# Hand-over from the first feed-forward layer to the rotary attention: Vector-engine order of the early query projection

A Trainium2 kernel in raw Bass, reviewed for correctness before it was run.

## The reference

~~~python
import numpy as np
import jax
import jax.numpy as jnp
def _softmax(x, axis=-1):
    return jax.nn.softmax(x, axis=axis)
def _gelu(x):
    return jax.nn.gelu(x, approximate=True)
def _silu(x):
    return jax.nn.silu(x)
def _sigmoid(x):
    return jax.nn.sigmoid(x)
def _layernorm(x, axis=-1, eps=1e-05):
    m = jnp.mean(x, axis=axis, keepdims=True)
    v = jnp.var(x, axis=axis, keepdims=True)
    return (x - m) / jnp.sqrt(v + eps)
def _scatter_add(tgt, idx, src, axis=0):
    return tgt.at[idx].add(src)
def _segment_sum(src, seg, n):
    return jax.ops.segment_sum(src, seg, n)
kernel_name = 'mk_hybrid_d1_jaxref_r8_5693bb'
def setup_inputs(seed: int=0):
    np.random.seed(seed)
    _w = jnp.asarray
    def _L0_attn_a_setup():
        import jax, jax.numpy as jnp
        import numpy as np
        NUM_HEADS = 16
        FOCUS_FACTOR = 1.6
        HEAD_REGION = {0: 0, 1: 1, 2: 2}
        def _region_multipliers(seq_len: int, num_heads: int, factor: float) -> jnp.ndarray:
            first_end = max(1, seq_len // 3)
            second_end = max(first_end + 1, 2 * seq_len // 3)
            pos = jnp.arange(seq_len)
            regions = [pos < first_end, (pos >= first_end) & (pos < second_end), pos >= second_end]
            mult = np.ones((num_heads, seq_len), dtype=np.float32)
            mult = jnp.asarray(mult)
            for h, r in HEAD_REGION.items():
                if h < num_heads:
                    mult = mult.at[h].set(1.0 + (factor - 1.0) * regions[r].astype(jnp.float32))
            return mult
        key = jax.random.key(seed)
        k1, k2, k3, k4, k5 = jax.random.split(key, 5)
        B, S, D = (2, 256, 128)
        return {'hidden_states': jax.random.normal(k1, (B, S, D), dtype=jnp.float32), 'c_attn_w': jax.random.normal(k2, (D, 3 * D), dtype=jnp.float32) * 0.02, 'c_attn_b': jax.random.normal(k3, (3 * D,), dtype=jnp.float32) * 0.02, 'c_proj_w': jax.random.normal(k4, (D, D), dtype=jnp.float32) * 0.02, 'c_proj_b': jax.random.normal(k5, (D,), dtype=jnp.float32) * 0.02}
    _L0_attn_a_in = _L0_attn_a_setup()
    def _L0_attn_b_setup():
        import jax, jax.numpy as jnp
        import numpy as np
        HIDDEN = 128
        N_HEADS = 16
        D_HEAD = HIDDEN // N_HEADS
        def _rope(q, k):
            B, H, N, d = q.shape
            inv_freq = 1.0 / 10000.0 ** (jnp.arange(0, d, 2, dtype=jnp.float32) / d)
            pos = jnp.arange(N, dtype=jnp.float32)
            thetas = pos[:, None] * inv_freq[None, :]
            cos, sin = (jnp.cos(thetas), jnp.sin(thetas))
            def rot(x):
                xp = x.reshape(B, H, N, d // 2, 2)
                xx, xy = (xp[..., 0], xp[..., 1])
                rx = xx * cos - xy * sin
                ry = xx * sin + xy * cos
                return jnp.stack([rx, ry], axis=-1).reshape(B, H, N, d)
            return (rot(q), rot(k))
        key = jax.random.key(seed)
        ks = jax.random.split(key, 9)
        B, N, Hd = (4, 256, HIDDEN)
        s = 1.0 / np.sqrt(Hd)
        return {'x': jax.random.normal(ks[0], (B, N, Hd), jnp.float32), 'Wq': jax.random.normal(ks[1], (Hd, Hd), jnp.float32) * s, 'bq': jax.random.normal(ks[2], (Hd,), jnp.float32) * 0.02, 'Wk': jax.random.normal(ks[3], (Hd, Hd), jnp.float32) * s, 'bk': jax.random.normal(ks[4], (Hd,), jnp.float32) * 0.02, 'Wv': jax.random.normal(ks[5], (Hd, Hd), jnp.float32) * s, 'bv': jax.random.normal(ks[6], (Hd,), jnp.float32) * 0.02, 'Wo': jax.random.normal(ks[7], (Hd, Hd), jnp.float32) * s, 'bo': jax.random.normal(ks[8], (Hd,), jnp.float32) * 0.02}
    _L0_attn_b_in = _L0_attn_b_setup()
    def _L0_ffn_setup():
        import jax, jax.numpy as jnp
        import numpy as np
        D_IN, D_HID = (128, 512)
        def _ternary(key, shape):
            return jax.random.randint(key, shape, -1, 2).astype(jnp.float32)
        def _tlin(x, w, s):
            return jnp.einsum('bsi,oi->bso', x, w) * s
        key = jax.random.key(seed)
        ks = jax.random.split(key, 12)
        inv = lambda fan: 1.0 / np.sqrt(fan).astype(np.float32)
        return {'x': jax.random.normal(ks[0], (4, 256, D_IN), dtype=jnp.float32), 'w1_w': _ternary(ks[1], (D_HID, D_IN)), 'w1_s': jax.random.uniform(ks[2], (D_HID,), dtype=jnp.float32) * inv(D_IN), 'w2_w': _ternary(ks[3], (D_HID, D_IN)), 'w2_s': jax.random.uniform(ks[4], (D_HID,), dtype=jnp.float32) * inv(D_IN), 'h1_w': _ternary(ks[5], (D_HID, D_HID)), 'h1_s': jax.random.uniform(ks[6], (D_HID,), dtype=jnp.float32) * inv(D_HID), 'h2_w': _ternary(ks[7], (D_HID, D_HID)), 'h2_s': jax.random.uniform(ks[8], (D_HID,), dtype=jnp.float32) * inv(D_HID), 'w3_w': _ternary(ks[9], (D_IN, D_HID)), 'w3_s': jax.random.uniform(ks[10], (D_IN,), dtype=jnp.float32) * inv(D_HID)}
    _L0_ffn_in = _L0_ffn_setup()
    _d = {'L0_attn_a_hidden_states': _L0_attn_a_in['hidden_states'], 'L0_attn_a_c_attn_w': _L0_attn_a_in['c_attn_w'], 'L0_attn_a_c_attn_b': _L0_attn_a_in['c_attn_b'], 'L0_attn_a_c_proj_w': _L0_attn_a_in['c_proj_w'], 'L0_attn_a_c_proj_b': _L0_attn_a_in['c_proj_b'], 'L0_attn_b_Wq': _L0_attn_b_in['Wq'], 'L0_attn_b_bq': _L0_attn_b_in['bq'], 'L0_attn_b_Wk': _L0_attn_b_in['Wk'], 'L0_attn_b_bk': _L0_attn_b_in['bk'], 'L0_attn_b_Wv': _L0_attn_b_in['Wv'], 'L0_attn_b_bv': _L0_attn_b_in['bv'], 'L0_attn_b_Wo': _L0_attn_b_in['Wo'], 'L0_attn_b_bo': _L0_attn_b_in['bo'], 'L0_ffn_w1_w': _L0_ffn_in['w1_w'], 'L0_ffn_w1_s': _L0_ffn_in['w1_s'], 'L0_ffn_w2_w': _L0_ffn_in['w2_w'], 'L0_ffn_w2_s': _L0_ffn_in['w2_s'], 'L0_ffn_h1_w': _L0_ffn_in['h1_w'], 'L0_ffn_h1_s': _L0_ffn_in['h1_s'], 'L0_ffn_h2_w': _L0_ffn_in['h2_w'], 'L0_ffn_h2_s': _L0_ffn_in['h2_s'], 'L0_ffn_w3_w': _L0_ffn_in['w3_w'], 'L0_ffn_w3_s': _L0_ffn_in['w3_s']}
    _x0 = _d['L0_attn_a_hidden_states']
    _d['L0_attn_a_hidden_states'] = jax.random.normal(jax.random.fold_in(jax.random.key(seed), 1), (16, 512, 128), dtype=_x0.dtype)
    del _x0
    return _d
def reference(L0_attn_a_hidden_states, L0_attn_a_c_attn_w, L0_attn_a_c_attn_b, L0_attn_a_c_proj_w, L0_attn_a_c_proj_b, L0_attn_b_Wq, L0_attn_b_bq, L0_attn_b_Wk, L0_attn_b_bk, L0_attn_b_Wv, L0_attn_b_bv, L0_attn_b_Wo, L0_attn_b_bo, L0_ffn_w1_w, L0_ffn_w1_s, L0_ffn_w2_w, L0_ffn_w2_s, L0_ffn_h1_w, L0_ffn_h1_s, L0_ffn_h2_w, L0_ffn_h2_s, L0_ffn_w3_w, L0_ffn_w3_s):
    def _L0_attn_a_ref(hidden_states, c_attn_w, c_attn_b, c_proj_w, c_proj_b):
        import jax, jax.numpy as jnp
        import numpy as np
        NUM_HEADS = 16
        FOCUS_FACTOR = 1.6
        HEAD_REGION = {0: 0, 1: 1, 2: 2}
        def _region_multipliers(seq_len: int, num_heads: int, factor: float) -> jnp.ndarray:
            first_end = max(1, seq_len // 3)
            second_end = max(first_end + 1, 2 * seq_len // 3)
            pos = jnp.arange(seq_len)
            regions = [pos < first_end, (pos >= first_end) & (pos < second_end), pos >= second_end]
            mult = np.ones((num_heads, seq_len), dtype=np.float32)
            mult = jnp.asarray(mult)
            for h, r in HEAD_REGION.items():
                if h < num_heads:
                    mult = mult.at[h].set(1.0 + (factor - 1.0) * regions[r].astype(jnp.float32))
            return mult
        B, S, D = hidden_states.shape
        H = NUM_HEADS
        hd = D // H
        qkv = hidden_states @ c_attn_w + c_attn_b
        q, k, v = jnp.split(qkv, 3, axis=-1)
        def _reshape(x):
            return x.reshape(B, S, H, hd).transpose(0, 2, 1, 3)
        q, k, v = (_reshape(q), _reshape(k), _reshape(v))
        scores = jnp.einsum('bhqd,bhkd->bhqk', q, k) / jnp.sqrt(jnp.float32(hd))
        causal = jnp.tril(jnp.ones((S, S), dtype=bool))
        mask_value = jnp.finfo(scores.dtype).min
        scores = jnp.where(causal[None, None], scores, mask_value)
        attn = jax.nn.softmax(scores, axis=-1)
        mult = _region_multipliers(S, H, FOCUS_FACTOR)
        scaled = attn * mult[None, :, None, :]
        scaled = scaled / jnp.sum(scaled, axis=-1, keepdims=True)
        div_heads = jnp.zeros((H,), dtype=bool)
        for h in HEAD_REGION:
            if h < H:
                div_heads = div_heads.at[h].set(True)
        attn = jnp.where(div_heads[None, :, None, None], scaled, attn)
        out = jnp.einsum('bhqk,bhkd->bhqd', attn, v)
        out = out.transpose(0, 2, 1, 3).reshape(B, S, D)
        out = out @ c_proj_w + c_proj_b
        return out
    def _L0_attn_b_ref(x, Wq, bq, Wk, bk, Wv, bv, Wo, bo):
        import jax, jax.numpy as jnp
        import numpy as np
        HIDDEN = 128
        N_HEADS = 16
        D_HEAD = HIDDEN // N_HEADS
        def _rope(q, k):
            B, H, N, d = q.shape
            inv_freq = 1.0 / 10000.0 ** (jnp.arange(0, d, 2, dtype=jnp.float32) / d)
            pos = jnp.arange(N, dtype=jnp.float32)
            thetas = pos[:, None] * inv_freq[None, :]
            cos, sin = (jnp.cos(thetas), jnp.sin(thetas))
            def rot(x):
                xp = x.reshape(B, H, N, d // 2, 2)
                xx, xy = (xp[..., 0], xp[..., 1])
                rx = xx * cos - xy * sin
                ry = xx * sin + xy * cos
                return jnp.stack([rx, ry], axis=-1).reshape(B, H, N, d)
            return (rot(q), rot(k))
        B, N, _ = x.shape
        H, d = (N_HEADS, D_HEAD)
        q = (x @ Wq.T + bq).reshape(B, N, H, d).transpose(0, 2, 1, 3)
        k = (x @ Wk.T + bk).reshape(B, N, H, d).transpose(0, 2, 1, 3)
        v = (x @ Wv.T + bv).reshape(B, N, H, d).transpose(0, 2, 1, 3)
        q, k = _rope(q, k)
        scores = jnp.einsum('bhnd,bhmd->bhnm', q, k) / jnp.sqrt(jnp.asarray(d, x.dtype))
        attn = jax.nn.softmax(scores, axis=-1)
        out = jnp.einsum('bhnm,bhmd->bhnd', attn, v)
        out = out.transpose(0, 2, 1, 3).reshape(B, N, H * d)
        return out @ Wo.T + bo
    def _L0_ffn_ref(x, w1_w, w1_s, w2_w, w2_s, h1_w, h1_s, h2_w, h2_s, w3_w, w3_s):
        import jax, jax.numpy as jnp
        import numpy as np
        D_IN, D_HID = (128, 512)
        def _ternary(key, shape):
            return jax.random.randint(key, shape, -1, 2).astype(jnp.float32)
        def _tlin(x, w, s):
            return jnp.einsum('bsi,oi->bso', x, w) * s
        h = jax.nn.silu(_tlin(x, w1_w, w1_s)) * _tlin(x, w2_w, w2_s)
        h = jax.nn.gelu(_tlin(h, h1_w, h1_s), approximate=False)
        h = jax.nn.gelu(_tlin(h, h2_w, h2_s), approximate=False)
        return _tlin(h, w3_w, w3_s)
    x = L0_attn_a_hidden_states
    x = x + _L0_attn_a_ref(_layernorm(x, axis=-1), L0_attn_a_c_attn_w, L0_attn_a_c_attn_b, L0_attn_a_c_proj_w, L0_attn_a_c_proj_b)
    x = x + _L0_ffn_ref(_layernorm(x, axis=-1), L0_ffn_w1_w, L0_ffn_w1_s, L0_ffn_w2_w, L0_ffn_w2_s, L0_ffn_h1_w, L0_ffn_h1_s, L0_ffn_h2_w, L0_ffn_h2_s, L0_ffn_w3_w, L0_ffn_w3_s)
    x = x + _L0_attn_b_ref(_layernorm(x, axis=-1), L0_attn_b_Wq, L0_attn_b_bq, L0_attn_b_Wk, L0_attn_b_bk, L0_attn_b_Wv, L0_attn_b_bv, L0_attn_b_Wo, L0_attn_b_bo)
    x = x + _L0_ffn_ref(_layernorm(x, axis=-1), L0_ffn_w1_w, L0_ffn_w1_s, L0_ffn_w2_w, L0_ffn_w2_s, L0_ffn_h1_w, L0_ffn_h1_s, L0_ffn_h2_w, L0_ffn_h2_s, L0_ffn_w3_w, L0_ffn_w3_s)
    return x
_drawn_inputs = setup_inputs
def setup_inputs(seed=0):
    import zlib
    import numpy as np
    out = dict(_drawn_inputs(seed))
    spreads = {}
    factors = {}
    for name, (base, spread) in spreads.items():
        noise = np.random.default_rng([zlib.crc32(name.encode()), seed]).standard_normal(out[name].shape)
        drawn = base * np.exp(spread * noise) if base else spread * noise
        out[name] = jnp.asarray(drawn.astype(out[name].dtype))
    for name, factor in factors.items():
        out[name] = (out[name] * factor).astype(out[name].dtype)
    return out
~~~

## The kernel before

This version deadlocked:

~~~text
DeadlockException: Deadlock detected!
simulate(): machine quiescent with 11 timeline(s) still parked — deadlock:
  core 0 I-12145: parked on SemWait { wait: SyncWait { sync_type: semaphore, id: 122, ant_name: Some("f_l2_ps"), wait_mode: sem_ge_imm, wait_value: Some(60), wait_reg: None }, receive_overhead_ns: 4 }
  core 0 I-28352: parked on SemWait { wait: SyncWait { sync_type: semaphore, id: 242, ant_name: Some("b_q_main"), wait_mode: sem_ge_imm, wait_value: Some(1), wait_reg: None }, receive_overhead_ns: 12 }
  core 0 I-3460: parked on SemWait { wait: SyncWait { sync_type: semaphore, id: 124, ant_name: Some("f_h2_hi"), wait_mode: sem_ge_imm, wait_value: Some(60), wait_reg: None }, receive_overhead_ns: 35 }
  core 0 I-3462: parked on DeviceAcquire { device: Engine { engine: Pool, component: WAIT_STAGE }, role: OTHER, parts: DeviceParts { mask: 65535, mode: 0 } }
  core 0 I-6767: parked on SemWait { wait: SyncWait { sync_type: semaphore, id: 122, ant_name: Some("f_l2_ps"), wait_mode: sem_ge_imm, wait_value: Some(60), wait_reg: None }, receive_overhead_ns: 7 }
  core 0 I-6769: parked on DeviceAcquire { device: Engine { engine: DVE, component: WAIT_STAGE }, role: OTHER, parts: DeviceParts { mask: 65535, mode: 0 } }
  core 0 I-6771: parked on DeviceAcquire { device: Engine { engine: DVE, component: WAIT_STAGE }, role: OTHER, parts: DeviceParts { mask: 65535, mode: 0 } }
[cut]
~~~

Parts that the change does not touch are left out, as marked.

~~~python
from contextlib import ExitStack
from dataclasses import dataclass
from typing import Callable
import concourse.bass as bass
import numpy as np
from concourse import mybir
F32 = mybir.dt.float32
F32R = mybir.dt.float32r
I32 = mybir.dt.int32
BF16 = mybir.dt.bfloat16
ALU = mybir.AluOpType
ACT = mybir.ActivationFunctionType
AX = mybir.AxisListType
P = 128
B = 16
S = 512
D = 128
H = 16
HD = D // H
T = S // P
F = 512
FT = F // P
EPS = 1e-5
FOCUS = 1.6
FOCUS_HEADS = 3
SCALE = float(HD) ** -0.5
PAIRS = H // 2
HALF = PAIRS // 2
GROUPS = H // 4
TERMS = 6
KROWS = TERMS * HD
AUG = 2
SIDE = P // 2
MASKED = -1.0e30
SCORE_BANKS = 3
PROBS = 8
STACKS = 3
VALUES = 3
LOADS = 2 * 16
W_LOW_AT = ((0, 19), (1, 13), (1, 5), (1, 5), (1, 5))
X_AHEAD = 3
FLAG_STEP = 8
W_AT = {"a": 0, "b": F, "h1": 2 * F, "h2": 2 * F + FT * F, "out": 2 * F + 2 * FT * F}
W_COLS = W_AT["out"] + FT * D
W_PIECES = [("prob0", "h1", FT * F), ("prob1", "h2", FT * F), ("o_raw", "a", F), ("o_raw", "b", F), ("o_raw", "out", FT * D)]
# ... lines 46 to 61 left out
def buffers(nc, ctx):
    def sb(name, shape, dt=F32):
        return ctx.enter_context(nc.sbuf_tensor(name, shape, dt))
    def dram(name, shape, dt):
        return nc.dram_tensor(name, shape, dt, kind="Internal").ap()
# ... lines 67 to 80 left out
    m["ps_out"] = ctx.enter_context(nc.psum_tensor("ps_out", [P, 512], F32))
    m["ps_score"] = ctx.enter_context(nc.psum_tensor("ps_score", [P, SCORE_BANKS, 512], F32))
    m["ps_max"] = ctx.enter_context(nc.psum_tensor("ps_max", [P, 4, 512], F32))
# ... lines 84 to 114 left out
    with ExitStack() as under:
        def low(name, shape, dt=F32):
            return under.enter_context(nc.sbuf_tensor(name, shape, dt))
# ... lines 118 to 133 left out
def program(nc, a, out):
    with ExitStack() as ctx:
        m = buffers(nc, ctx)
        setup(nc, lambda name: ctx.enter_context(nc.semaphore(name)), m, a)
        own = []
        def sem(name):
            own.append(nc.alloc_semaphore(name=name))
# ... lines 141 to 245 left out
def norm_on_pool(pool, m, s, b, f):
    pool.wait_ge(s["moments"], count(2, b, 2))
    if f is not None and b == 0:
        pool.wait_ge(f["xT_ps"], B)
    wait(pool, s["xhat"], b)
# ... lines 251 to 269 left out
CAUSAL_AT = {"k": 3, "nm1": 1, "v": 5, "proj": 8, "xT": 9, "nm0": 13, "q": 13, "weigh": (4, 5, 6, 7, 7), "out": 8,
# ... lines 271 to 273 left out
ROTARY_AT = {"k": 3, "nm1": 3, "kr": 6, "v": 15, "proj": 14, "xT": 19, "nm0": 23, "q": 23, "qr": 27,
# ... lines 275 to 278 left out
class Plan:
    def __init__(self, causal):
# ... lines 281 to 304 left out
        self.steps = B + 4
        self.rotary = not causal
        self.scores = [[(2 * G + half, j, at, w) for half, j, at, w in pieces] for G in range(GROUPS) for pieces in per_group]
        self.diagonals = diagonals * GROUPS
# ... lines 309 to 324 left out
def attention(nc, sem, m, a, tag, causal, f):
    w = a[tag]
    rotary = not causal
    plan = Plan(causal)
    BEATS, BLOCKS, SLOT, AT = plan.beats, plan.blocks, plan.at, plan.at
    MAXES = BEATS
# ... lines 331 to 340 left out
    W_Q, W_K, W_V, W_QR, W_KR, W_O = range(6)
    EARLY = {"q": 2, "qr": 2, "k": 2, "kr": 2, "v": 1} if rotary else {}
    LOOP_END = B + 2
# ... lines 344 to 372 left out
    def turn_before(turns, banks, n, at):
        while True:
# ... lines 375 to 379 left out
            if turns[at] and on(n, turns[at][1]):
                name, lag, k = turns[at]
                if not early(name, n - lag):
                    return name, n - lag, k
    def act_bank_free(pe, n, name, k=0):
        before = turn_before(act_turns, SCORE_BANKS, n, act_at[name, k])
        if before is None:
            return
        name, b, k = before
# ... lines 389 to 394 left out
    def dve_banks_free(pe, n, name, k=0):
        before = turn_before(dve_turns, 2, n, dve_at[name, k])
        if before is None:
            return
        name, b, k = before
# ... lines 400 to 416 left out
    def sync_begin(sp, before):
        if before is not None:
            sp.wait_ge(before.s["proj"], B)
        sp.dma_start(m["weights"][:], w["w"].rearrange("n k m -> k n m")).then_inc(s["loads"], 16)
# ... lines 421 to 647 left out
    def statistics(dve, b):
        done = (f["resid"], b + 1) if rotary else (m["x_in"][b % X_AHEAD], 16 * (b // X_AHEAD + 1))
        norm_stats(dve, m, s, b, done)
    def project(dve, b, name, i):
        if b == 0:
            dve.wait_ge(s["loads"], 48 if rotary else 32)
        dve.wait_ge(s[f"{name}_ps"], b + 1)
        wait(dve, s["parts"], count(2, b, i - 1))
        bank = linear_bank(name, b)
        if not rotary:
            dve.tensor_scalar(m["qf"][:, i], bank, m["bias_col"][:, i:i + 1],
                              1.0 if i else SCALE, ALU.add, ALU.mult).then_inc(s[name], 1)
            return
        dve.scalar_tensor_tensor(out=m["qf"][:, i], in0=bank, scalar=m["bias_col"][:, i:i + 1],
                                 in1=m["rope"][:, 2 * i], op0=ALU.add, op1=ALU.mult).then_inc(s[f"{name}_main"], 1)
    def turn(dve, b, name, i):
        dve.wait_ge(s[f"{name}r_ps"], b + 1)
        wait(dve, s[name], b)
# ... lines 666 to 695 left out
    def vector(dve, n, lo=0, hi=BEATS):
        for i in range(lo, hi):
# ... lines 698 to 700 left out
            if on(n, -1):
                if i == AT["D_stats"]:
                    statistics(dve, n + 1)
                if i == AT["D_q"]:
                    project(dve, n + 1, "q", 0)
                if rotary and i == AT["D_qr"]:
                    turn(dve, n + 1, "q", 0)
            if on(n, 0):
                if i == AT["D_k"] and not early("k", n):
                    project(dve, n, "k", 1)
                if rotary and i == AT["D_kr"] and not early("kr", n):
                    turn(dve, n, "k", 1)
                if (n, i) == (0, AT["D_bias"]):
                    whole_bias(dve, m["ps_out"][:, 0:D])
# ... lines 715 to 755 left out
    def scalar(act, n, lo=0, hi=BEATS):
# ... lines 757 to 760 left out
        for i in range(lo, hi):
# ... lines 762 to 769 left out
            for lag, G in plan.out_due(i):
                if on(n, lag):
                    group_out(act, n - lag, G)
            if not on(n, 2):
                continue
            b = n - 2
# ... lines 776 to 841 left out
        else:
            pe.wait_ge(s["prob"], count(2 * BEATS, b, 2 * plan.reads[k] + 2))
        for j, out, w, where in products:
            for g in range(4):
                beat, lo = where[g // 2]
                last = pe.matmul(m["ps_out"][32 * g:32 * g + HD + 1, out:out + w],
                                 m["v_aug"][b % VALUES][:, j, 4 * G + g, :], prob(b, beat)[:, g % 2, lo:lo + w],
                                 start=(first and j == products[0][0]), stop=(out + w == S),
                                 skip_group_check=True)
        last.then_inc(s["pv"], 1)
    def turn_maxima(pe, n, b, h):
        pe.wait_ge(s["nm"], count(2, b, h + 1))
        act_bank_free(pe, n, f"nm{h}")
        for t in range(T):
            last = pe.transpose(act_bank(f"nm{h}")[0:16, P // 2 * t:P // 2 * (t + 1)].bitcast(BF16),
                                m["nm_parts"][:, t, h].rearrange("p a b c -> p (a b c)"), m["ident_b"][:])
        last.then_inc(s[f"nm_ps{h}"], 1)
    def turn_x(pe, n, b):
        pe.wait_ge(s["xhat"], b + 1)
        if rotary and b == 0:
            pe.wait_ge(f["xT"], B)
        elif rotary and b == 1:
            pe.wait_ge(s["bias"], 1)
        elif rotary and b == 2:
            pe.wait_ge(s["k_turn"], 2)
        else:
            act_bank_free(pe, n, "xT")
        for t in range(T):
            last = pe.transpose(act_bank("xT")[:, P * t:P * (t + 1)], m["xhat"][:, t, :], m["ident"][:])
        last.then_inc(s["xT_ps"], 1)
    def linear(pe, n, b, name, which, free=None):
        if b == 0:
            pe.wait_ge(s["loads"], 48 if rotary else 32)
        if free is None:
            dve_banks_free(pe, n, name)
        else:
            pe.wait_ge(*free)
        pe.wait_ge(s["xT"], b + 1)
        to = linear_bank(name, b)
        if name != "v":
            pe.matmul(to, m["weights"][:, which], m["xT"][:], start=True, stop=True).then_inc(s[f"{name}_ps"], 1)
            return
        for t in range(T):
            last = pe.matmul(to[:, P * t:P * (t + 1)], m["xT"][:, P * t:P * (t + 1)], m["weights"][:, W_V],
                             start=True, stop=True)
        last.then_inc(s["v_ps"], 1)
    def fill_linear(pe, b, name):
        before = {"q": ("xT", b + 1), "qr": ("q_main", b + 1), "k": ("q_turn", b + 1), "kr": ("k_main", b + 1),
                  "v": ("k_turn", b + 1)}[name]
        which = {"q": W_Q, "qr": W_QR, "k": W_K, "kr": W_KR, "v": W_V}[name]
        linear(pe, 0, b, name, which, (s[before[0]], before[1]))
    def bias_product(pe, bank):
        pe.wait_ge(s["v_bias_wide"], 1)
        if rotary:
            pe.wait_ge(s["v"], 1)
        pe.matmul(bank, m["v_bias_wide"][:], m["weights"][:, W_O], start=True, stop=True).then_inc(s["bias_ps"], 1)
    def output_product(pe, n, b):
        pe.wait_ge(s["oT"], b + 1)
        if n < LOOP_END:
            dve_banks_free(pe, n, "proj")
        else:
            pe.wait_ge(s["o_raw"], count(GROUPS, B))
            pe.wait_ge(s["resid"], b)
        for t in range(T):
            last = pe.matmul(proj_bank(b)[:, P * t:P * (t + 1)], m["oT"][:, P * t:P * (t + 1)],
                             m["weights"][:, W_O], start=True, stop=True)
        last.then_inc(s["proj"], 1)
    def misc_work(pe, n, i):
        if i == SLOT["nm1"] and on(n, 2):
            turn_maxima(pe, n, n - 2, 1)
        if i == SLOT["nm0"] and on(n, 1):
            turn_maxima(pe, n, n - 1, 0)
        if i == SLOT["proj"] and on(n, 4) and n < LOOP_END:
            output_product(pe, n, n - 4)
        if on(n, -1):
            if i == SLOT["xT"]:
                turn_x(pe, n, n + 1)
            if i == SLOT["q"]:
                linear(pe, n, n + 1, "q", W_Q)
            if rotary and i == SLOT["qr"]:
                linear(pe, n, n + 1, "qr", W_QR)
        if not on(n, 0):
            return
        if (n, i) == (0, 0):
            bias_product(pe, m["ps_out"][:, 0:D])
        if i == SLOT["k"] and not early("k", n):
            linear(pe, n, n, "k", W_K)
        if rotary and i == SLOT["kr"] and not early("kr", n):
            linear(pe, n, n, "kr", W_KR)
        if i == SLOT["v"]:
            linear(pe, n, n, "v", W_V)
    def tensor(pe, n, lo=0, hi=BEATS):
        for i in range(lo, hi):
            for part in AT["order"]:
                if part == "S" and on(n, 2):
                    scores(pe, n, i)
                if part == "M" and on(n, 1):
                    maxes(pe, n, i)
                for lag, k in plan.block_due(i):
                    if part == "W" and on(n, lag):
                        weigh(pe, n - lag, k)
                if part == "X":
                    misc_work(pe, n, i)
    own = dict(sync_begin=sync_begin, sync_fill=sync_fill, pool_begin=pool_begin, pool_fill=pool_fill, ones=ones,
               widen_bias=widen_bias, norm=norm, high=high, middle_low=middle_low, weighted=weighted,
               statistics=statistics, project=project, turn=turn, whole_bias=whole_bias, invert=invert,
               residual=residual, copy_xT=copy_xT, values=values, turn_x=turn_x, fill_linear=fill_linear,
               bias_product=bias_product, output_product=output_product)
    return Stage(s, plan, sync, pool_step, vector, scalar, tensor, own)
FFN_SEMS = ("halved", "flag_moved", "moments", "var", "rstd", "xhat", "xT_ps", "xT_hi",
            "xT", "a_ps", "b_ps", "tanh", "ut", "h1f", "h1_hi", "h1", "l2_ps", "h2f", "h2_hi", "h2", "l3_ps", "h3f",
            "h3_hi", "h3", "yT_ps", "yT", "y_ps", "resid", "stored")
def feed_forward(nc, m, a, out, s):
    xT, tanh, ut, h1f, hf, h, yT = m["ffn_xT"], m["tanh"], m["ut"], m["h1f"], m["hf"], m["h"], m["yT"]
    w_hi, w_lo = m["w_hi"], m["w_lo"]
    def has(l, b):
        return l * B <= b < (l + 1) * B
    def misc(b):
        return m["ps_b"][:, 1] if b % B == 0 else m["ps_misc"]
    def sync(sp):
        for b in range(B):
            sp.wait_ge(s["resid"], B + b + 1)
            sp.dma_start(out[b].rearrange("(t p) d -> p t d", p=P), m["x"][:, b]).then_inc(s["stored"], 16)
        sp.wait_ge(s["stored"], 16 * B)
    def low(pool, b, k, columns):
        for f in columns:
            pool.wait_ge(s[f"h{k}_hi"], count(FT, b, f + 1))
            pool.tensor_tensor(h[k][:, 1, f], hf[k][:, f % 2], h[k][:, 0, f], ALU.subtract).then_inc(s[f"h{k}"], 1)
    def pool_layer(pool, l, before, after):
        first, left = B * l, before.parts
        norm_rstd(pool, m, s, first)
        before.pool(pool, B + 1, 0, 6)
        norm_rstd(pool, m, s, first + 1)
        before.pool(pool, B + 1, 6)
        left["weighted"](pool, B - 2)
        for r in range(B):
            b = first + r
            if r + 2 < B:
                norm_rstd(pool, m, s, b + 2)
            if after is None or r < B - 2:
                low(pool, b, 2, range(FT))
                if r == 0:
                    left["weighted"](pool, B - 1)
                low(pool, b, 3, range(FT))
                if after is not None and r == B - 3:
                    after.parts["ones"](pool, (0,))
                    after.parts["widen_bias"](pool)
                    after.parts["norm"](pool, 0)
                continue
            fill = after.parts
            if r == B - 2:
                low(pool, b, 2, range(FT))
                fill["high"](pool, 0, "q", 0)
                low(pool, b, 3, range(0, 2))
                fill["middle_low"](pool, 0, 0)
                low(pool, b, 3, range(2, 4))
                fill["high"](pool, 0, "k", 1)
                fill["middle_low"](pool, 0, 1)
            if r == B - 1:
                low(pool, b, 2, range(FT))
                fill["norm"](pool, 1)
                low(pool, b, 3, range(FT))
                fill["pool_fill"](pool)
    def gated(dve, n, f):
        dve.wait_ge(s["tanh"], count(FT, n, f + 1))
        dve.scalar_tensor_tensor(out=ut[:, f % 2], in0=tanh[:, f % 2], scalar=1.0,
                                 in1=m["ps_a"][:, f % 2], op0=ALU.add, op1=ALU.mult).then_inc(s["ut"], 1)
        dve.wait_ge(s["ut"], count(FT, n, f + 1))
        dve.wait_ge(s["b_ps"], count(FT, n, f + 1))
        dve.scalar_tensor_tensor(out=h1f[:, f % 2], in0=m["ps_b"][:, f % 2],
                                 scalar=m["s_gate"][:, f:f + 1], in1=ut[:, f % 2],
                                 op0=ALU.mult, op1=ALU.mult).then_inc(s["h1f"], 1)
    def split(dve, n, f):
        dve.wait_ge(s["h1f"], count(FT, n, f + 1))
        if f == 0:
            wait(dve, s["l2_ps"], count(FT, n))
        dve.tensor_copy(h[1][:, 0, f], h1f[:, f % 2]).then_inc(s["h1_hi"], 1)
        dve.wait_ge(s["h1_hi"], count(FT, n, f + 1))
        dve.tensor_tensor(h[1][:, 1, f], h1f[:, f % 2], h[1][:, 0, f], ALU.subtract).then_inc(s["h1"], 1)
    def xT_low(dve, b):
        dve.wait_ge(s["xT_hi"], b + 1)
        dve.tensor_tensor(xT[:, 1], misc(b), xT[:, 0], ALU.subtract).then_inc(s["xT"], 1)
    def add_y(dve, b):
        dve.wait_ge(s["y_ps"], b + 1)
        dve.tensor_tensor(m["x"][:, b % B], m["ps_out"][:].rearrange("p (t d) -> p t d", t=T), m["x"][:, b % B], ALU.add)\
            .then_inc(s["resid"], 1)
    def vector_layer(dve, l, before, after):
        first, left = B * l, before.parts
        def normed(b):
            norm_stats(dve, m, s, b, (before.s["resid"], b % B + 1))
            norm_apply(dve, m, s, b)
        normed(first)
        norm_stats(dve, m, s, first + 1, (before.s["resid"], 2))
        before.vector(dve, B + 1)
        xT_low(dve, first)
        norm_apply(dve, m, s, first + 1)
        for r in range(-1, B - 1):
            b = first + r
            gated(dve, b + 1, 0)
            gated(dve, b + 1, 1)
            if r == -1:
                dve.wait_ge(before.s["pv"], count(before.plan.blocks, B))
            if 0 <= r < B - 2:
                normed(b + 2)
            split(dve, b + 1, 0)
            split(dve, b + 1, 1)
            if r == -1:
                left["invert"](dve, B - 1)
                left["residual"](dve, B - 2)
            if r == 0:
                left["residual"](dve, B - 1)
            if r > 0:
                add_y(dve, b - 1)
            if after is not None and r == B - 2:
                after.parts["project"](dve, 0, "q", 0)
                after.parts["turn"](dve, 0, "q", 0)
            gated(dve, b + 1, 2)
            split(dve, b + 1, 2)
            if after is not None and r == B - 2:
                after.parts["project"](dve, 0, "k", 1)
                after.parts["turn"](dve, 0, "k", 1)
            gated(dve, b + 1, 3)
            if r < B - 2:
                xT_low(dve, b + 2)
            split(dve, b + 1, 3)
            if after is not None and r == B - 3:
                after.parts["statistics"](dve, 0)
            if after is not None and r == B - 2:
                after.parts["whole_bias"](dve, m["ps_misc"][:, 0:D])
                after.parts["statistics"](dve, 1)
        add_y(dve, first + B - 2)
        if after is None:
            add_y(dve, first + B - 1)
            return
        fill = after.parts
        after.vector(dve, 1, 0, 8)
        fill["project"](dve, 1, "q", 0)
        after.vector(dve, 1, 8, 10)
        fill["turn"](dve, 1, "q", 0)
        after.vector(dve, 1, 10, 12)
        add_y(dve, first + B - 1)
        after.vector(dve, 1, 12, 14)
        fill["project"](dve, 1, "k", 1)
        after.vector(dve, 1, 14, 16)
        fill["turn"](dve, 1, "k", 1)
        after.vector(dve, 1, 16)
    def gelu(act, b, k, f, reader):
        act.wait_ge(s[f"l{k}_ps"], count(FT, b, f + 1))
        wait(act, s[f"h{k}"], count(FT, b, f - 1))
        act.activation(hf[k][:, f % 2], m["ps_hid"][:, f % 2], ACT.Gelu,
                       scale=m["s_col"][:, k, f:f + 1]).then_inc(s[f"h{k}f"], 1)
        act.wait_ge(s[f"h{k}f"], count(FT, b, f + 1))
        if f == 0:
            wait(act, s[reader], b if reader == "yT_ps" else count(FT, b))
        act.activation(h[k][:, 0, f], hf[k][:, f % 2], ACT.Copy).then_inc(s[f"h{k}_hi"], 1)
    def gate(act, n, f):
        act.wait_ge(s["a_ps"], count(FT, n, f + 1))
        wait(act, s["ut"], count(FT, n, f - 1))
        act.activation(tanh[:, f % 2], m["ps_a"][:, f % 2], ACT.Tanh, scale=m["s_half"][:, f:f + 1])\
            .then_inc(s["tanh"], 1)
    def xT_high(act, b):
        act.wait_ge(s["xT_ps"], b + 1)
        wait(act, s["b_ps"], count(FT, b))
        act.activation(xT[:, 0], misc(b), ACT.Copy).then_inc(s["xT_hi"], 1)
    def scalar_layer(act, l, before, after):
        first = B * l
        if l == 0:
            act.wait_ge(s["halved"], 2)
        before.scalar(act, B + 1, 0, 12)
        xT_high(act, first)
        before.scalar(act, B + 1, 12)
        gate(act, first, 0)
        gate(act, first, 1)
        before.scalar(act, B + 2)
        for r in range(-1, B):
            b = first + r
            fill = after is not None
            for f in range(FT):
                if r >= 0:
                    gelu(act, b, 2, f, "l3_ps")
                if fill and (r, f) == (B - 2, 0):
                    after.parts["copy_xT"](act, 0)
            if r + 1 < B:
                gate(act, b + 1, 2)
            if r == 0:
                act.wait_ge(before.s["proj"], B)
            if r >= 0:
                gelu(act, b, 3, 0, "yT_ps")
                gelu(act, b, 3, 1, "yT_ps")
            if fill and r == B - 1:
                after.parts["copy_xT"](act, 1)
            if r + 1 < B:
                gate(act, b + 1, 3)
            if r + 2 < B:
                xT_high(act, b + 2)
            if fill and r == B - 2:
                after.parts["values"](act, 0)
            if r >= 0:
                gelu(act, b, 3, 2, "yT_ps")
                gelu(act, b, 3, 3, "yT_ps")
            if r + 2 < B:
                gate(act, b + 2, 0)
                gate(act, b + 2, 1)
            if r >= 0:
                act.wait_ge(s["yT_ps"], b + 1)
                wait(act, s["y_ps"], b)
                act.activation(yT[:], m["ps_out"][:], ACT.Identity, scale=m["s3_col"][:, 0:1]).then_inc(s["yT"], 1)
    def transposes(pe, b):
        pe.wait_ge(s["xhat"], b + 1)
        wait(pe, s["xT"], b)
        for t in range(T):
            last = pe.transpose(misc(b)[:, P * t:P * (t + 1)], m["xhat"][:, t, :], m["ident"][:])
        last.then_inc(s["xT_ps"], 1)
    def tensor_layer(pe, l, before, after, whole):
        first, left, over = B * l, before.parts, before.s
        weights = (w_hi, w_lo) if whole else (w_hi,)
        def product(to, cols, moving, begin, last):
            pairs = [(w, part) for w in weights for part in range(2)]
            for i, (w, part) in enumerate(pairs):
                mm = pe.matmul(to, w[:, cols], moving(part), start=begin and i == 0,
                               stop=last and i == len(pairs) - 1)
            return mm
        def layer(b, k, columns, between=None):
            for f in columns:
                if k == 2:
                    wait(pe, s["h3f" if f < 2 else "h2f"], count(FT, b, f - 1))
                else:
                    pe.wait_ge(s["h2f" if f < 2 else "h3f"], count(FT, b, f + 3 if f < 2 else f - 1))
            for i in range(FT):
                if columns[0] == 0:
                    pe.wait_ge(s[f"h{k - 1}"], count(FT, b, i + 1))
                for f in columns:
                    at = W_AT[f"h{k - 1}"] + F * i + P * f
                    mm = product(m["ps_hid"][:, f % 2], slice(at, at + P),
                                 lambda part: h[k - 1][:, part, i], i == 0, i == FT - 1)
                    if i == FT - 1:
                        mm.then_inc(s[f"l{k}_ps"], 1)
                if between is not None and i == 1:
                    between()
        def gates(n, f):
            if f == 0:
                pe.wait_ge(s["xT"], n + 1)
            for name, done, reader in (("a", "a_ps", "ut"), ("b", "b_ps", "h1f")):
                wait(pe, s[reader], count(FT, n, f - 1))
                at = W_AT[name] + P * f
                product(m[f"ps_{name}"][:, f % 2], slice(at, at + P), lambda part: xT[:, part],
                        True, True).then_inc(s[done], 1)
        pe.wait_ge(over["resid"], B - 2)
        gates(first, 0)
        gates(first, 1)
        before.tensor(pe, B + 2)
        gates(first, 2)
        gates(first, 3)
        pe.wait_ge(over["prob"], count(2 * before.plan.beats, B))
        transposes(pe, first + 1)
        left["output_product"](pe, B + 2, B - 2)
        gates(first + 1, 0)
        gates(first + 1, 1)
        for r in range(B):
            b = first + r
            fill = after.parts if after is not None else None
            layer(b, 2, (0,))
            if fill and r == B - 2:
                fill["turn_x"](pe, -1, 0)
            layer(b, 2, (1,))
            if fill and r == B - 2:
                fill["fill_linear"](pe, 0, "q")
            layer(b, 2, (2,))
            if fill and r == B - 2:
                fill["fill_linear"](pe, 0, "qr")
            layer(b, 2, (3,))
            if fill and r == B - 2:
                fill["fill_linear"](pe, 0, "k")
            if r > 0:
                turn_y(pe, b - 1)
            if r + 1 < B:
                gates(b + 1, 2)
            if r == 0:
                left["output_product"](pe, B + 3, B - 1)
            if fill and r == B - 2:
                fill["fill_linear"](pe, 0, "kr")
            if fill and r == B - 1:
                after.tensor(pe, 1, 0, 2)
                layer(b, 3, (0, 1), lambda: after.tensor(pe, 1, 2, 4))
                after.tensor(pe, 1, 4, 6)
                fill["turn_x"](pe, 0, 1)
            else:
                layer(b, 3, (0, 1))
            if r + 1 < B:
                gates(b + 1, 3)
            if r + 2 < B:
                transposes(pe, b + 2)
            if fill and r == B - 2:
                fill["fill_linear"](pe, 0, "v")
            layer(b, 3, (2,))
            if fill and r == B - 2:
                fill["bias_product"](pe, m["ps_misc"][:, 0:D])
            if fill and r == B - 1:
                after.tensor(pe, 1, 6, 8)
            layer(b, 3, (3,))
            if fill and r == B - 1:
                fill["fill_linear"](pe, 1, "q")
                after.tensor(pe, 1, 8, 10)
            if r + 2 < B:
                gates(b + 2, 0)
                gates(b + 2, 1)
            if r == 0:
                pe.wait_ge(over["resid"], B)
            wait(pe, s["resid"], b)
            for i in range(FT):
                pe.wait_ge(s["h3"], count(FT, b, i + 1))
                at = W_AT["out"] + D * i
                mm = product(m["ps_out"][:], slice(at, at + D), lambda part: h[3][:, part, i], i == 0, i == FT - 1)
            mm.then_inc(s["yT_ps"], 1)
        if after is not None:
            fill["fill_linear"](pe, 1, "qr")
            after.tensor(pe, 1, 10, 12)
        turn_y(pe, first + B - 1)
        if after is not None:
            after.tensor(pe, 1, 12, 13)
            fill["fill_linear"](pe, 1, "k")
# ... lines 1263 to 1324 left out
def kernel(**inputs):
# ... lines 1326 to 1329 left out
    a = {k[3:]: nc.dram_tensor(k, v.shape, mybir.dt.from_np(v.dtype), kind="ExternalInput").ap()
# ... lines 1331 to 1334 left out
    out = nc.dram_tensor("out", (B, S, D), F32, kind="ExternalOutput").ap()
# ... lines 1336 to 1339 left out
~~~

## The change

In the last trips of the first feed-forward layer, the kernel already starts the rotary attention's block 0. Its projections pass one after another through a PSUM bank that the feed-forward layer no longer needs. The change makes the Vector engine run the query's two steps, `project` and `turn`, straight after the first two `gated` calls of trip `B - 2`, ahead of the `split` calls. The Tensor engine can then issue the rotated query product between columns of the second hidden layer without waiting on work that needs those columns.

~~~diff
--- before.py
+++ after.py
@@ -1038,8 +1038,11 @@
         for r in range(-1, B - 1):
             b = first + r
             gated(dve, b + 1, 0)
             gated(dve, b + 1, 1)
+            if after is not None and r == B - 2:
+                after.parts["project"](dve, 0, "q", 0)
+                after.parts["turn"](dve, 0, "q", 0)
             if r == -1:
                 dve.wait_ge(before.s["pv"], count(before.plan.blocks, B))
             if 0 <= r < B - 2:
                 normed(b + 2)
@@ -1051,11 +1054,8 @@
             if r == 0:
                 left["residual"](dve, B - 1)
             if r > 0:
                 add_y(dve, b - 1)
-            if after is not None and r == B - 2:
-                after.parts["project"](dve, 0, "q", 0)
-                after.parts["turn"](dve, 0, "q", 0)
             gated(dve, b + 1, 2)
             split(dve, b + 1, 2)
             if after is not None and r == B - 2:
                 after.parts["project"](dve, 0, "k", 1)
~~~

## The check

The check is the build for the chip, then a run in the instruction-level simulator with its race detector on. The run must end, and the outputs must be finite and agree with the reference within bounds. The ways it can end:

A. it passes
B. a data race: two accesses to the same memory (SBUF, PSUM or DRAM) that nothing orders, a PSUM bank conflict among them
C. a semaphore race: a wait that different increments can meet, or an increment or clear that is not ordered with a wait and can change what the wait sees
D. deadlock or hang: instructions wait on each other for ever, whether the build finds the cycle, the simulator stops, or the run times out
E. NaN or inf turns up in an output or on the way
F. wrong values: finite, but they differ from the reference by more than the check allows
G. a read of memory that was never written or still holds another tile's data, or an access out of bounds
H. the build refuses the kernel: no space, an operand or instruction that the hardware rules do not allow, or a check of the builder such as low-precision accumulation
I. the chip stops the program with an error

## The review, before the run

**The old cycle.** Here l = 0, r = 14, b = 14. The Tensor engine runs layer-2 columns 0, 1 and 2, then `fill_linear(pe, 0, "qr")`, which waits for `q_main` ≥ 1. The Vector engine raised `q_main` only after `split(dve, 15, 0)`, whose `wait(dve, s["l2_ps"], count(FT, n))` needs 60. Count 60 comes from column 3 of `layer(14, 2, ...)`, which the Tensor engine issues after the parked "qr" product. This matches the dump: `b_q_main` ≥ 1, `f_l2_ps` ≥ 60 twice (DVE and Activation), and Pool on `f_h2_hi` ≥ 60.

**New order, query.** DVE runs `gated(15,0)`, `gated(15,1)`, project q, turn q, `split(15,0)`.
- Both gates need `a_ps`/`b_ps` 61 and 62, which `gates(b + 2, 0/1)` raised in r = 13.
- Project q needs `q_ps` 1. That product follows layer-2 column 1 and needs `xT` 1 from `copy_xT(act, 0)`, which follows `gelu(14,2,0)`. None of these needs `split(15,*)` or `add_y(13)`: layer 2 of block 14 reads `h1` up to 60, complete in r = 13.
- The dump shows PE already at "qr", so `turn_x`, `copy_xT` and the q product do complete.
- Turn q needs `qr_ps` 1, now released by `q_main`. PE then issues column 3, `l2_ps` reaches 60, and the splits run.

**Rest of trip 14.**
- `fill_linear k` needs `q_turn` 1, raised before the splits. PE goes on to `turn_y(13)` and `gates(15,2)`, which need `ut` and `h1f` at 61, raised by `gated(15,0)`.
- `add_y(13)` gets `y_ps` 14. `gated(15,2)` gets `tanh` 63 and `b_ps` 63.
- Project k follows `split(15,2)`, raises `k_main` and releases "kr". That comes before `layer(14,3,(0,1))`, which needs `h2` 57..60 from Pool. Pool does those four before `high` q.
- Turn k releases "v". Activation reaches `values(0)` after `gelu(14,3,0/1)` and `gate(15,3)`, and neither needs "v". `bias_product` then has `v` 1, and `whole_bias` follows.
- Pool runs `high` q before `low(14,3,0..1)`; q is ready early. `high` k comes after all of `low(14,3)`, so the `yT` product does not wait on it.

**Trip 15.**
- `turn_x(pe, 0, 1)` needs `bias` 1 and `xhat` 2, from `whole_bias` and `norm(1)` after `statistics(1)`.
- Project q of block 1 needs `parts` ≥ 1, given by `middle_low(0,0)`. Project k needs 2.
- `add_y(15)` needs `turn_y(15)`, which PE issues before beat 12, while DVE has only beats up to 11 ahead of it. No cycle shows.

**PSUM.** The fill appears to pass one retired bank along a chain: transpose, copy, q, project, qr, turn, k. Each linear product waits for the previous reader through the table in `fill_linear`. The move keeps that chain. `ps_out` alternates between y product, Activation copy, `turn_y` and `add_y`, and `wait(pe, s["resid"], b)` still asks for 14 after `add_y(13)`.

**SBUF.** Project writes `qf[:, 0]` from the bank, `bias_col` and `rope`. It waits for `loads` 48, and its `parts` count is −1 at block 0, so no wait is needed. The passed `split` calls use `h1f` and `h[1]`; `add_y` uses `x` and `ps_out`. By name nothing overlaps.

**Counts and arithmetic.** No increment is added or removed, and each affected semaphore keeps its incrementing engine. Operands, shapes and dtypes are unchanged, so numerics are too.

**Least trust.** The body of `turn` and the allocations under `under` are not shown. Before the move, both `h1f` halves were already consumed when `turn` ran; now they are live. A `turn` scratch sharing memory with `h1f` would corrupt values, though `qf` itself could not share it, since `gated(15,2)` would already have overwritten it at the old place. The omitted end of `tensor_layer`, with "kr" and the remaining beats, lies past the point the dump reached.

Chances: A 0.70, B 0.06, C 0.02, D 0.14, E 0.01, F 0.04, G 0.01, H 0.01, I 0.01.

Forecast: A.

## The result

The version passed the check. It also gave the right result on a Trainium2 chip.

## Why

**The Tensor–Vector cycle over `l2_ps`.** In the earlier version the Tensor engine, at r = 14 of the first feed-forward layer (b = 14), issues layer-2 columns 0, 1 and 2. It then runs `fill["fill_linear"](pe, 0, "qr")`, and column 3 comes after that. "qr" waits through the entry `"qr": ("q_main", b + 1)`, that is `q_main` ≥ 1.

The Vector engine's order there was `gated(15,0)`, `gated(15,1)`, `split(15,0)`, `split(15,1)`, `add_y(13)`, project q. `split(15,0)` holds `wait(dve, s["l2_ps"], count(FT, n))`, which is 60. Count 60 is column 3 of block 14. So Tensor waited for project q, which stood behind a wait on a column that Tensor issues later. The dump has both ends: `b_q_main` ≥ 1 and `f_l2_ps` ≥ 60.

**A second cycle in the same old order.** `add_y(13)` also stood ahead of project q and needs `y_ps` 14. By the names this comes from `turn_y(pe, b - 1)`, which Tensor issues after "qr" and after "k". Its body is left out. Moving project q past the splits alone would not have been enough; it had to pass `add_y(13)` too, and it does.

**Why the new place is reachable.** Project q now needs `q_ps` 1, issued after layer-2 column 1 of block 14. That column reads `h1` up to 60, raised by the block-14 splits in r = 13. The gates before project q need `a_ps`/`b_ps` 61 and 62, from `gates(b + 2, 0)` and `gates(b + 2, 1)` in r = 13. The dump shows Tensor already past the q product, so that path had been walked.

**Turn q moved along with project q.** "k" waits for `q_turn` 1 and stands before `turn_y(13)` on Tensor. If only `project` had moved, turn q would still sit behind `add_y(13)`. Tensor would park at "k" while `add_y(13)` waited for `turn_y(13)`. That variant was not run.

**The key projection.** Project k stands behind `gated(15,2)`, which needs `b_ps` 63. Tensor issues `gates(b + 1, 2)` before "kr", so the gate is served first. "kr" ahead of those gates would close a loop again; not run.

**The bank.** The first writer waits on `pe.wait_ge(f["xT"], B)`. Count 16 comes from `xT_low(15)`, the last reader of `ps_misc` in the first feed-forward layer. After that, each linear product in the chain waits for the previous reader by the table in `fill_linear`, and the move leaves this chain alone. That the chain lives in `ps_misc` is inferred, since the bank mapping is left out.

**`h[1]`.** The splits still wait for `l2_ps` 60 before they overwrite what layer 2 of block 14 reads. Dropping that wait would not have ended the deadlock, since `add_y(13)` still stood ahead of project q, and it would have let the splits overwrite operands of column 3.

**Not settled.** The rest of `turn` after its first two waits, the bodies of `high` and `values` and the allocations under `under` are left out. That `turn` shares no memory with `h1f` rests on the passing run, not on a printed line.

## On a chip

The VectorE page of the Trainium skill reports that a Vector instruction may read stale what the Vector instruction just before it wrote, unless a semaphore stands between them; whether this simulator models that is not shown. For the moved pair the code answers it: `turn` opens with `dve.wait_ge(s[f"{name}r_ps"], b + 1)`, and the Tensor engine issues "qr" only after `q_main`. The right result on a Trainium2 chip agrees, as one observation.

## The review in hindsight

The review was right. Two steps decided it: it placed `split(15,0)` and column 3 in code order to get the old cycle, and then checked the new place with "None of these needs `split(15,*)` or `add_y(13)`". Following k, "kr", "v" and the start of trip 15 past the point the dump reached was also needed, because a removed deadlock can expose another one.

Two small flaws remain. "The old cycle" is presented as one loop through `l2_ps`. `add_y(13)` closed a second loop through `y_ps`, visible from `add_y(dve, b - 1)` standing ahead of the old project q and `turn_y(pe, b - 1)` standing after "qr" and "k". The review covers that edge only for the new order, in "`add_y(13)` gets `y_ps` 14".

The second flaw is the argument that `qf` cannot share memory with `h1f` because `gated(15,2)` "would already have overwritten it at the old place". The printed earlier version stopped before it reached that place, so it proves nothing about it. The doubt about a scratch in `turn` was fair, and the passing run answers it.

## What to carry to other kernels

When work of the next stage is woven into a running one, write down each engine's order around the insertion. For every wait, check that its producer does not stand behind a wait on something the waiter issues later. After moving a step to break a cycle, look at every wait it used to stand behind: here both `split(15,0)` and `add_y(13)` blocked it, and the dump showed only the first. Then trace on past the old stopping point, since the earlier run says nothing about what follows it.
